# Transposed adjacency product of the hypergraph and GCN layers done per 64-node graph, with the PSUM layout, its readers and the completion counts reworked

A Trainium2 kernel in raw Bass, reviewed for correctness before it was run.

## The reference

~~~python
import numpy as np
import jax
import jax.numpy as jnp
def _softmax(x, axis=-1):
    return jax.nn.softmax(x, axis=axis)
def _gelu(x):
    return jax.nn.gelu(x, approximate=True)
def _silu(x):
    return jax.nn.silu(x)
def _sigmoid(x):
    return jax.nn.sigmoid(x)
def _layernorm(x, axis=-1, eps=1e-5):
    m = jnp.mean(x, axis=axis, keepdims=True)
    v = jnp.var(x, axis=axis, keepdims=True)
    return (x - m) / jnp.sqrt(v + eps)
def _scatter_add(tgt, idx, src, axis=0):
    return tgt.at[idx].add(src)
def _segment_sum(src, seg, n):
    return jax.ops.segment_sum(src, seg, n)
kernel_name = 'mk_adj_preln_d4_adj_512_411138'
def setup_inputs(seed: int = 0):
    np.random.seed(seed)
    _w = jnp.asarray
    def _rec_inputs():
        import jax
        import jax.numpy as jnp
        _gk = jax.random.key(seed)
        x = 7.22e-05 + 1 * jax.random.normal(jax.random.fold_in(_gk, 1), (128, 64, 512), jnp.float32)
        _w = (1.0 + jnp.arange(64, dtype=jnp.float32)) ** -0.5
        _w = _w / _w.mean()
        _pij = jnp.clip(0.0625 * _w[:, None] * _w[None, :], 0.0, 1.0)
        _a = jax.random.uniform(jax.random.fold_in(_gk, 2), (128, 64, 64)) < _pij
        _a = jnp.logical_or(_a, jnp.swapaxes(_a, -1, -2))
        _a = jnp.logical_or(_a, jnp.eye(64, dtype=bool))
        _af = _a.astype(jnp.float32)
        _af = _af * jax.random.uniform(jax.random.fold_in(_gk, 3), (128, 64, 64), jnp.float32, 0.05, 1)
        adj = _af
        return x, adj
    x, adj = _rec_inputs()
    def _L0_gnn_setup():
        import jax, jax.numpy as jnp
        import numpy as np
        EPS_LN = 1e-05
        def hypergraph_conv(x, adj, W, b):
            N, C, _ = adj.shape
            H = (adj != 0).astype(x.dtype)
            w = adj.reshape(N, -1)[:, :C]
            xw = jnp.einsum('ncd,hd->nch', x, W)
            Dn = jnp.einsum('nce,ne->nc', H, w)
            Dn = jnp.where(Dn > 0, 1.0 / Dn, 0.0)
            Be = H.sum(axis=1)
            Be = jnp.where(Be > 0, 1.0 / Be, 0.0)
            m = Be[:, :, None] * jnp.einsum('nce,nch->neh', H, xw)
            out = Dn[:, :, None] * jnp.einsum('nce,neh->nch', H, m)
            return out + b
        def layer_norm(x, g, b):
            mu = jnp.mean(x, axis=-1, keepdims=True)
            var = jnp.var(x, axis=-1, keepdims=True)
            return (x - mu) * jax.lax.rsqrt(var + EPS_LN) * g + b
        key = jax.random.key(seed)
        ks = jax.random.split(key, 4)
        N, C, Din, Dh, Dout = (16, 1024, 512, 1024, 512)
        x = jax.random.normal(ks[0], (N, C, Din), dtype=jnp.float32)
        adj = jax.random.uniform(ks[1], (N, C, C), dtype=jnp.float32, minval=0.1, maxval=1.0)
        W1 = jax.random.normal(ks[2], (Dh, Din), dtype=jnp.float32) * (1.0 / np.sqrt(Din))
        b1 = jnp.zeros((Dh,), dtype=jnp.float32)
        gamma = jnp.ones((Dh,), dtype=jnp.float32)
        beta = jnp.zeros((Dh,), dtype=jnp.float32)
        W2 = jax.random.normal(ks[3], (Dout, Dh), dtype=jnp.float32) * (1.0 / np.sqrt(Dh))
        b2 = jnp.zeros((Dout,), dtype=jnp.float32)
        return {'x': x, 'adj': adj, 'W1': W1, 'b1': b1, 'gamma': gamma, 'beta': beta, 'W2': W2, 'b2': b2}
    _L0_gnn_all = _L0_gnn_setup()
    _L0_gnn_in = {k: v for k, v in _L0_gnn_all.items() if k in ('W1', 'b1', 'gamma', 'beta', 'W2', 'b2', )}
    del _L0_gnn_all
    def _L1_gnn_setup():
        import jax, jax.numpy as jnp
        import numpy as np
        B, N, F_IN, F_HID, F_OUT = (32, 1024, 512, 512, 512)
        def _gcn_layer(x, adj, W, b):
            support = jnp.einsum('bnf,fh->bnh', x, W)
            return jnp.einsum('bnm,bmh->bnh', adj, support) + b
        key = jax.random.key(seed)
        ks = jax.random.split(key, 8)
        def xavier(k, fan_in, fan_out):
            bound = float(np.sqrt(6.0 / (fan_in + fan_out)))
            return jax.random.uniform(k, (fan_in, fan_out), jnp.float32, -bound, bound)
        return {'batch_graph': jax.random.normal(ks[0], (B, N, F_IN), jnp.float32), 'adj': jax.random.uniform(ks[1], (B, N, N), jnp.float32), 'W1': xavier(ks[2], F_IN, F_HID), 'b1': jnp.zeros((F_HID,), jnp.float32), 'W2': xavier(ks[3], F_HID, F_HID), 'b2': jnp.zeros((F_HID,), jnp.float32), 'W3': xavier(ks[4], F_HID, F_OUT), 'b3': jnp.zeros((F_OUT,), jnp.float32)}
    _L1_gnn_all = _L1_gnn_setup()
    _L1_gnn_in = {k: v for k, v in _L1_gnn_all.items() if k in ('W1', 'b1', 'W2', 'b2', 'W3', 'b3', )}
    del _L1_gnn_all
    def _L2_gnn_setup():
        import jax, jax.numpy as jnp
        import numpy as np
        B, N, DIN, DOUT, K = (4, 2048, 512, 512, 3)
        key = jax.random.key(seed)
        ks = jax.random.split(key, 8)
        X = jax.random.normal(ks[0], (B, N, DIN), dtype=jnp.float32)
        A = jax.random.uniform(ks[1], (B, N, N), dtype=jnp.float32)
        Wv = jax.random.normal(ks[2], (DIN, DOUT), dtype=jnp.float32) * 0.02
        bv = jax.random.normal(ks[3], (DOUT,), dtype=jnp.float32) * 0.02
        aw = jax.random.normal(ks[4], (2 * DOUT, 1), dtype=jnp.float32) * 0.05
        ab = jax.random.normal(ks[5], (1,), dtype=jnp.float32) * 0.05
        Wk = jax.random.normal(ks[6], (K, DIN, DOUT), dtype=jnp.float32) * 0.02
        bk = jax.random.normal(ks[7], (K, DOUT), dtype=jnp.float32) * 0.02
        return {'X': X, 'A': A, 'Wv': Wv, 'bv': bv, 'aw': aw, 'ab': ab, 'Wk': Wk, 'bk': bk}
    _L2_gnn_all = _L2_gnn_setup()
    _L2_gnn_in = {k: v for k, v in _L2_gnn_all.items() if k in ('Wv', 'bv', 'aw', 'ab', 'Wk', 'bk', )}
    del _L2_gnn_all
    def _L3_gnn_setup():
        import jax, jax.numpy as jnp
        import numpy as np
        EPS = 1e-06
        key = jax.random.key(seed)
        k1, k2, k3 = jax.random.split(key, 3)
        B, N, F, O = (8, 4096, 512, 512)
        x = jax.random.normal(k1, (B, N, F), dtype=jnp.float32)
        adj = jax.random.uniform(k2, (B, N, N), dtype=jnp.float32)
        W = jax.random.normal(k3, (O, 2 * F), dtype=jnp.float32) * (1.0 / np.sqrt(2 * F))
        return {'x': x, 'adj': adj, 'W': W}
    _L3_gnn_all = _L3_gnn_setup()
    _L3_gnn_in = {k: v for k, v in _L3_gnn_all.items() if k in ('W', )}
    del _L3_gnn_all
    return {
        "x": x,
        "adj": adj,
        "L0_gnn_W1": _L0_gnn_in["W1"],
        "L0_gnn_b1": _L0_gnn_in["b1"],
        "L0_gnn_gamma": _L0_gnn_in["gamma"],
        "L0_gnn_beta": _L0_gnn_in["beta"],
        "L0_gnn_W2": _L0_gnn_in["W2"],
        "L0_gnn_b2": _L0_gnn_in["b2"],
        "L1_gnn_W1": _L1_gnn_in["W1"],
        "L1_gnn_b1": _L1_gnn_in["b1"],
        "L1_gnn_W2": _L1_gnn_in["W2"],
        "L1_gnn_b2": _L1_gnn_in["b2"],
        "L1_gnn_W3": _L1_gnn_in["W3"],
        "L1_gnn_b3": _L1_gnn_in["b3"],
        "L2_gnn_Wv": _L2_gnn_in["Wv"],
        "L2_gnn_bv": _L2_gnn_in["bv"],
        "L2_gnn_aw": _L2_gnn_in["aw"],
        "L2_gnn_ab": _L2_gnn_in["ab"],
        "L2_gnn_Wk": _L2_gnn_in["Wk"],
        "L2_gnn_bk": _L2_gnn_in["bk"],
        "L3_gnn_W": _L3_gnn_in["W"],
    }
def reference(x, adj, L0_gnn_W1, L0_gnn_b1, L0_gnn_gamma, L0_gnn_beta, L0_gnn_W2, L0_gnn_b2, L1_gnn_W1, L1_gnn_b1, L1_gnn_W2, L1_gnn_b2, L1_gnn_W3, L1_gnn_b3, L2_gnn_Wv, L2_gnn_bv, L2_gnn_aw, L2_gnn_ab, L2_gnn_Wk, L2_gnn_bk, L3_gnn_W):
    import jax
    import jax.numpy as jnp
    def _L0_gnn_ref(x, adj, W1, b1, gamma, beta, W2, b2):
        import jax, jax.numpy as jnp
        import numpy as np
        EPS_LN = 1e-05
        def hypergraph_conv(x, adj, W, b):
            N, C, _ = adj.shape
            H = (adj != 0).astype(x.dtype)
            w = adj.reshape(N, -1)[:, :C]
            xw = jnp.einsum('ncd,hd->nch', x, W)
            Dn = jnp.einsum('nce,ne->nc', H, w)
            Dn = jnp.where(Dn > 0, 1.0 / Dn, 0.0)
            Be = H.sum(axis=1)
            Be = jnp.where(Be > 0, 1.0 / Be, 0.0)
            m = Be[:, :, None] * jnp.einsum('nce,nch->neh', H, xw)
            out = Dn[:, :, None] * jnp.einsum('nce,neh->nch', H, m)
            return out + b
        def layer_norm(x, g, b):
            mu = jnp.mean(x, axis=-1, keepdims=True)
            var = jnp.var(x, axis=-1, keepdims=True)
            return (x - mu) * jax.lax.rsqrt(var + EPS_LN) * g + b
        h = jax.nn.relu(hypergraph_conv(x, adj, W1, b1))
        h = layer_norm(h, gamma, beta)
        y = hypergraph_conv(h, adj, W2, b2)
        return y + x
    def _L1_gnn_ref(batch_graph, adj, W1, b1, W2, b2, W3, b3):
        import jax, jax.numpy as jnp
        import numpy as np
        B, N, F_IN, F_HID, F_OUT = (32, 1024, 512, 512, 512)
        def _gcn_layer(x, adj, W, b):
            support = jnp.einsum('bnf,fh->bnh', x, W)
            return jnp.einsum('bnm,bmh->bnh', adj, support) + b
        x = jax.nn.relu(_gcn_layer(batch_graph, adj, W1, b1))
        x = jax.nn.relu(_gcn_layer(x, adj, W2, b2))
        out = _gcn_layer(x, adj, W3, b3)
        return out
    def _L2_gnn_ref(X, A, Wv, bv, aw, ab, Wk, bk):
        import jax, jax.numpy as jnp
        import numpy as np
        B, N, DIN, DOUT, K = (4, 2048, 512, 512, 3)
        d = Wv.shape[1]
        Xw = X @ Wv + bv
        sj = Xw @ aw[:d, 0]
        si = Xw @ aw[d:, 0]
        e = jax.nn.leaky_relu(sj[:, None, :] + si[:, :, None] + ab[0], negative_slope=0.2)
        alpha_matrix = A * jnp.exp(e)
        transition = alpha_matrix / (jnp.sum(alpha_matrix, axis=-1, keepdims=True) + 1e-12)
        H = jnp.zeros(X.shape[:-1] + (d,), dtype=X.dtype)
        Xk = X
        for k in range(Wk.shape[0]):
            H = H + Xk @ Wk[k] + bk[k]
            Xk = jnp.einsum('bij,bjd->bid', transition, Xk)
        return jax.nn.relu(H)
    def _L3_gnn_ref(x, adj, W):
        import jax, jax.numpy as jnp
        import numpy as np
        EPS = 1e-06
        deg = jnp.sum(adj, axis=-1, keepdims=True)
        agg = jnp.einsum('bij,bjf->bif', adj, x) / jnp.maximum(deg, EPS)
        cat = jnp.concatenate([x, agg], axis=2)
        out = jnp.einsum('bnf,of->bno', cat, W)
        return jax.nn.relu(out)
    h = jnp.maximum(_layernorm(x, axis=-1), 0.0)
    x = x + _L0_gnn_ref(h, adj, L0_gnn_W1, L0_gnn_b1, L0_gnn_gamma, L0_gnn_beta, L0_gnn_W2, L0_gnn_b2)
    h = jnp.maximum(_layernorm(x, axis=-1), 0.0)
    x = x + _L1_gnn_ref(h, adj, L1_gnn_W1, L1_gnn_b1, L1_gnn_W2, L1_gnn_b2, L1_gnn_W3, L1_gnn_b3)
    h = jnp.maximum(_layernorm(x, axis=-1), 0.0)
    x = x + _L2_gnn_ref(h, adj, L2_gnn_Wv, L2_gnn_bv, L2_gnn_aw, L2_gnn_ab, L2_gnn_Wk, L2_gnn_bk)
    h = jnp.maximum(_layernorm(x, axis=-1), 0.0)
    x = x + _L3_gnn_ref(h, adj, L3_gnn_W)
    return x
_drawn_inputs = setup_inputs
def setup_inputs(seed=0):
    import zlib
    import numpy as np
    out = dict(_drawn_inputs(seed))
    spreads = {'L0_gnn_b1': (0.0, 0.1),
     'L0_gnn_gamma': (1.0, 0.2),
     'L0_gnn_beta': (0.0, 0.1),
     'L0_gnn_b2': (0.0, 0.284),
     'L1_gnn_b1': (0.0, 0.336),
     'L1_gnn_b2': (0.0, 0.8),
     'L1_gnn_b3': (0.0, 2.0)}
    factors = {'L2_gnn_Wv': 8.0,
     'L2_gnn_bv': 64.0,
     'L2_gnn_aw': 8.0,
     'L2_gnn_Wk': 8.0,
     'L2_gnn_bk': 64.0,
     'L3_gnn_W': 8.0}
    for name, (base, spread) in spreads.items():
        noise = np.random.default_rng([zlib.crc32(name.encode()), seed]).standard_normal(out[name].shape)
        drawn = base * np.exp(spread * noise) if base else spread * noise
        out[name] = jnp.asarray(drawn.astype(out[name].dtype))
    for name, factor in factors.items():
        out[name] = (out[name] * factor).astype(out[name].dtype)
    return out
~~~

## The kernel before

This version passed the check below.

Parts that the change does not touch are left out, as marked.

~~~python
from contextlib import ExitStack
import numpy as np
import concourse.bass as bass
from concourse import mybir
P = 128
SLOTS = 4
F32 = mybir.dt.float32
F32R = mybir.dt.float32r
ALU = mybir.AluOpType
ACT = mybir.ActivationFunctionType
AX_X = mybir.AxisListType.X
EPS_LN = 1e-5
EPS_ALPHA = 1e-12
EPS_DEG = 1e-6
LEAK = 0.2
def order_hyper():
    return [
        ("resid", 0), ("resid", 1), ("lin1", 0), ("mid", 0), ("lin1", 1), ("hprep_n", 0), ("mid", 1), ("midnorm", 0),
        ("adj0", 3), ("stats_n", 0), ("adj0hi", 3), ("stats_n", 1), ("midnorm", 1), ("lin1", 2), ("residb", 0),
        ("hprep_n", 1), ("mid", 2), ("resid", 2), ("tra", 0), ("hprep_n", 2), ("norm_n", 0), ("tra", 1), ("resid", 3),
        ("midnorm", 2), ("lin1", 3), ("trb", 0), ("lina", 0), ("residb", 1), ("lina", 1), ("mid", 3), ("residb", 2),
        ("tra", 2), ("trb", 1), ("hprep_n", 3), ("linb", 0), ("midnorm", 3), ("norm_n", 1), ("binc_n", 0), ("trb", 2),
# ... lines 23 to 64 left out
ORDERS = [order_hyper(), order_gcn(), order_diffuse(), order_mean()]
RENAMED = [
# ... lines 67 to 81 left out
LAST = last_groups(ORDERS)
SPLIT_AFTER = [
# ... lines 84 to 88 left out
PLACE = [[0, 1, 2, 3], [4, 5, 0], [3, 2, 1]]
RAW = 4
# ... lines 91 to 99 left out
def graph_stack(nc, x, adj, adj_t, w0a, w0b, gamma_c, b0a, beta_c, b0b, w1, b1, wv_t, bv_c, aw_c, ab, wk, bk, w3_t, out):
    rows, F = x.shape
    N = adj.shape[1]
    HID = w0a.shape[1]
    TILES = rows // P
    GROUPS = TILES // SLOTS
    KB = F // P
    assert 2 * N == P and HID == 2 * F and F == 512 and TILES % SLOTS == 0
    with ExitStack() as ctx:
        def sb(name, shape, dt=F32):
            return ctx.enter_context(nc.sbuf_tensor(name, shape, dt))
        def sem(name):
            return ctx.enter_context(nc.semaphore(name))
# ... lines 113 to 165 left out
        D_SUM, D_POS, D_ZERO, D_SAFE, D_INV, D_OUT, M_SUM, DM_SUM = range(8)
        score = sb("score", [P, 6, SLOTS])
        S_J, S_I, S_IB, S_SUM, S_EPS, S_INV = range(6)
        ps = ctx.enter_context(nc.psum_tensor("ps", [P, SLOTS, 2, F], F32))
# ... lines 170 to 172 left out
        diag_hi, diag_lo = inc_t, binc_lo
        def quarters(ap):
            return ap.rearrange("p k (q n) -> p (k q) n", n=2 * P)
        sum_full = [quarters(vecs[:, 2 * u:2 * u + 2, :]) for u in range(2)]
        sum_hi = [quarters(w_hi[:, 1, 2:4, :]), quarters(w_hi[:, 2, 0:2, :])]
        sum_lo = [quarters(w_lo[:, 1, 2:4, :]), quarters(w_lo[:, 2, 0:2, :])]
        def c11_at(u):
            return wide[:, 2 * u, 0:F]
        def c12_at(u):
            return wide[:, 2 * u + 1, 0:F]
        def c22_at(u):
            return (vj_bc, vi_bc)[u][:]
        def a21_at(u):
            return wide[:, 2 * u + 1, F + P:F + 3 * P]
        def halves(t):
            both = ps[:, t, :, :].rearrange("p a (k h n) -> p (a k) h n", h=2, n=P)
            return both[:, :, 0, :], both[:, :, 1, :]
        def blocks(ap):
            return ap.rearrange("p (k n) -> p k n", n=P)
        aw_spread, beta_spread = blocks(wide[:, 2, :]), blocks(wide[:, 3, :])
        def f32(ap):
            return ap.bitcast(F32)
        x_loaded = [sem(f"x_loaded{t}") for t in range(SLOTS)]
        x_stored = [sem(f"x_stored{t}") for t in range(SLOTS)]
        raw_loaded = [sem(f"raw_loaded{i}") for i in range(RAW)]
        s = sems("", "adj_loaded rows_loaded stats moments deviation norm resid split_hi split_lo "
                     "final raw_hi raw_lo raw_lo_v raw_scaled cols_loaded vec_loaded b1_loaded wv_loaded "
                     "pool_const ready spread spread_used vec_const vec_out aw_sum const_cols const_sum bk_loaded bk_sum")
        s0 = sems("l0_", "inc w_sum w_hi w_lo size binc hyp m_hi d_sum degree dm_sum "
                         "adj0 adj0_hi adj0_left adj0_lo lin1 affine relu2 stats2 moments2 deviation2 "
                         "norm2 tra tra_hi tra_lo lina trb trb_hi trb_lo linb rowb_hi rowb_lo adjb "
                         "res_b res_beta")
# ... lines 205 to 217 left out
        IN_PAIR = {"products": ("p1", "p2", "p6", "p5", "p7", "p3", "p4"), "copied": ("p1", "p6", "p5"),
                   "sums": ("s1", "s2", "s4"), "corners": ("c11", "c22", "c12"), "row_hi": ("a", "b")}
        def wait_pair(eng, done, step, g, u, before=0):
            steps = IN_PAIR[done]
            eng.wait_ge(s3[done], (np_(g, u) - before) * len(steps) - len(steps) + steps.index(step) + 1)
        def target(layer, g, name):
            if not name.endswith("_n"):
# ... lines 225 to 228 left out
        FULL = GROUPS - 1
# ... lines 230 to 237 left out
        BETA0 = 2 * KB
        def wait_split(eng, blocks):
            by_vector = min(blocks, block_end[0]) // 2
            eng.wait_ge(s["raw_lo"], blocks - by_vector)
            if by_vector:
                eng.wait_ge(s["raw_lo_v"], by_vector)
# ... lines 244 to 344 left out
                groups(sp, layer, body)
            for t in range(SLOTS):
                sp.wait_ge(x_stored[t], 16 * 4 * GROUPS)
        @block.tensor
        def _(pe):
            def product(out_ap, lhs_hi, lhs_lo, rhs_hi, rhs_lo, start=True, stop=True, **checks):
                nc.tensor.matmul(out_ap, lhs_hi, rhs_hi, start=start, stop=False, **checks)
                nc.tensor.matmul(out_ap, lhs_hi, rhs_lo, start=False, stop=False, **checks)
                return nc.tensor.matmul(out_ap, lhs_lo, rhs_hi, start=False, stop=stop, **checks)
            def linear(bank, t, place, start=True, stop=True, **checks):
                for k in range(KB):
                    last = product(ps[:, t, bank, :], col_hi[:, t, k * P:(k + 1) * P], col_lo[:, t, k * P:(k + 1) * P],
                                   w_hi[:, place, k, :], w_lo[:, place, k, :],
                                   start=start and k == 0, stop=stop and k == KB - 1, **checks)
                return last
            def mix_transposed(t):
                for k in range(KB):
                    at = ps[:, t, k // 2, (k % 2) * 2 * P:(k % 2 + 1) * 2 * P]
                    nc.tensor.matmul(at, row_hi[:, t, k * P:(k + 1) * P],
                                     adj_both[:, t, :, :].rearrange("p h n -> p (h n)"), start=k % 2 == 0, stop=False,
                                     skip_group_check=True)
                    last = nc.tensor.matmul(at[:, 0:P], row_lo[:, t, k * P:(k + 1) * P], adj_hi[:, t, :],
                                            start=False, stop=True, skip_group_check=True)
                return last
            def seventh(bank, lhs_hi, lhs_lo, op, start=True):
                slot, half = bank
                for j in range(2):
                    place, k = W3_PLACE[op, j]
                    last = product(ps[:, slot, half, :], lhs_hi[:, j * P:(j + 1) * P], lhs_lo[:, j * P:(j + 1) * P],
                                   w_hi[:, place, k, :], w_lo[:, place, k, :], start=start and j == 0, stop=j == 1,
                                   skip_group_check=True)
                return last
            def mix(bank, t, start=True, slot=None):
                return product(ps[:, t if slot is None else slot, bank, :], adj_hi[:, t, :], adj_lo[:, t, :], row_hi[:, t, :], row_lo[:, t, :],
                               start=start)
            def transposes(t, rows):
                for k in range(KB):
                    last = nc.tensor.transpose(ps[:, t, 0, k * P:(k + 1) * P], rows[:, k * P:(k + 1) * P], ident[:])
                return last
            def hyper(g, name, t, i):
                if name == "hyp":
                    pe.wait_ge(s0["binc"], i)
                    if not first(g):
                        pe.wait_ge(s["final"], i - SLOTS)
                    nc.tensor.matmul(ps[:, t, 0, 0:P + 2], inc_t[:, t, :], binc_w[:, t, :], start=True, stop=False)
                    nc.tensor.matmul(ps[:, t, 0, 0:P], inc_t[:, t, :], binc_lo[:, t, :], start=False, stop=True
                                     ).then_inc(s0["hyp"], 1)
                if name == "adj0":
                    pe.wait_ge(s0["d_sum"], i)
                    pe.wait_ge(s["split_lo"], nl(0, g, t))
                    if first(g) and t == SLOTS - 1:
                        pe.wait_ge(s["vec_out"], 2)
                    mix_transposed(t).then_inc(s0["adj0"], 1)
                if name == "lin1":
                    pe.wait_ge(s0["adj0_lo"], i)
                    if first(g):
                        wait_split(pe, BETA0)
                    linear(0, t, PLACE[0][0])
                    linear(1, t, PLACE[0][1]).then_inc(s0["lin1"], 1)
                if name in ("tra", "trb"):
                    pe.wait_ge(s0["norm2"] if name == "tra" else s0["tra_lo"], i)
                    transposes(t, wide[:, t, 0:F] if name == "tra" else wide[:, t, F:HID]).then_inc(s0[name], 1)
                if name == "lina":
                    pe.wait_ge(s0["tra_lo"], i)
                    if first(g):
                        wait_split(pe, block_end[0])
                    linear(1, t, PLACE[0][2], stop=False).then_inc(s0["lina"], 1)
                if name == "linb":
                    pe.wait_ge(s0["trb_lo"], i)
                    linear(1, t, PLACE[0][3], start=False).then_inc(s0["linb"], 1)
                if name == "adjb":
                    pe.wait_ge(s0["rowb_lo"], i)
                    mix(0, t).then_inc(s0["adjb"], 1)
            def gcn(g, name, t, i):
                c = int(name[3])
                if name == "adj0":
                    pe.wait_ge(s["split_lo"], nl(1, g, t))
                    pe.wait_ge(s1["asplit_lo"], i)
                    pe.wait_ge(s["final"], nl(1, g, t) - SLOTS)
                elif name in ("adj1", "adj2"):
                    pe.wait_ge(s1[f"row{c - 1}_lo"], i)
                if name.startswith("adj"):
                    mix_transposed(t).then_inc(s1[name], 1)
                else:
                    pe.wait_ge(s1[f"adj{c}_lo"], i)
                    if c == 0 and first(g):
                        wait_split(pe, block_end[1])
                    if c < 2:
                        pe.wait_ge(s1[f"bias{c}"], i)
                    linear(1, t, PLACE[1][c], start=c == 2, skip_group_check=True).then_inc(s1[name], 1)
            def diffuse(g, name, t, i):
                if name == "tr":
                    pe.wait_ge(s["norm"], nl(2, g, t))
                    if first(g):
                        pe.wait_ge(s1["adj2_lo"], n(FULL, t))
                    transposes(t, normed[:, t, :]).then_inc(s2["tr"], 1)
                if name == "lin2":
                    pe.wait_ge(s2["tr_lo"], i)
# ... lines 443 to 451 left out
                if name == "tt":
                    pe.wait_ge(s2["alpha"], 4 * i)
                    nc.tensor.transpose(ps[:, t, 0, 0:P], edge(t), ident[:]).then_inc(s2["tt"], 1)
                if name == "lin1":
                    pe.wait_ge(s2["tt_lo"], i)
                    linear(0, t, PLACE[2][1], stop=False)
                if name == "adj1":
                    pe.wait_ge(s2["row2_lo"], i)
                    mix(0, t, start=False).then_inc(s2["adj1"], 1)
                if name == "lin0":
                    linear(1, t, PLACE[2][0], stop=False)
                if name == "adj0":
                    pe.wait_ge(s2["row1_lo"], i)
                    mix(1, t, start=False).then_inc(s2["adj0"], 1)
            def mean(g, name, t, i):
                u = t
# ... lines 468 to 477 left out
                if name == "p1":
# ... lines 479 to 482 left out
                    else:
                        pe.wait_ge(s3["rowb_lo"], np_(g, u) - 2)
                    seventh((a, 1), col_hi[:, a, 0:2 * P], col_lo[:, a, 0:2 * P], "B11").then_inc(s3["products"], 1)
                if name == "p2":
                    if first(g):
                        pe.wait_ge(s["final"], nl(3, g, b) - SLOTS)
                    else:
                        pe.wait_ge(s3["mixed"], n(g, a) - SLOTS)
                    seventh((b, 1), col_hi[:, a, 2 * P:F], col_lo[:, a, 2 * P:F], "B21").then_inc(s3["products"], 1)
                if name == "p6":
                    wait_pair(pe, "copied", "p1", g, u)
                    pe.wait_ge(s3["sum_lo"], 2 * np_(g, u) - 1)
                    seventh((a, 1), sum_hi[u][:, 1, :], sum_lo[u][:, 1, :], "T2", start=False).then_inc(s3["products"], 1)
                if name == "p5":
                    wait_pair(pe, "sums", "s4", g, u)
                    seventh((a, 0), sum_hi[u][:, 0, :], sum_lo[u][:, 0, :], "T1").then_inc(s3["products"], 1)
                if name == "p7":
                    wait_pair(pe, "copied", "p6", g, u)
                    pe.wait_ge(s3["sum_lo"], 2 * np_(g, u))
                    seventh((a, 1), sum_hi[u][:, 2, :], sum_lo[u][:, 2, :], "T3", start=False).then_inc(s3["products"], 1)
                if name == "p3":
                    wait_pair(pe, "copied", "p5", g, u)
                    seventh((a, 0), sum_hi[u][:, 3, :], sum_lo[u][:, 3, :], "B22", start=False).then_inc(s3["products"], 1)
                if name == "p4":
                    wait_pair(pe, "corners", "c22", g, u)
                    pe.wait_ge(s3["tr_lo"], n(g, b))
                    seventh((a, 1), col_hi[:, b, 2 * P:F], col_lo[:, b, 2 * P:F], "T4", start=False).then_inc(s3["products"], 1)
                if name == "ag":
                    pe.wait_ge(s3["rowa_lo" if t % 2 == 0 else "rowb_lo"], np_(g, t // 2))
                    pe.wait_ge(s3["asplit_lo"], i)
                    mix(1 - t % 2, t, slot=t | 1).then_inc(s3["ag"], 1)
            WORK = [(hyper, ("hyp", "adj0", "lin1", "tra", "lina", "trb", "linb", "adjb")),
# ... lines 515 to 517 left out
            def body(layer, g, order):
                for name, t in order:
                    L, G = target(layer, g, name)
# ... lines 521 to 523 left out
            pe.wait_ge(s["const_cols"], 1)
            nc.tensor.matmul(ps[:, 1, 1, 0:1], ones[:], cj_tmp, start=True, stop=True).then_inc(s["const_sum"], 1)
            pe.wait_ge(s["spread"], 1)
            pe.wait_ge(s["wv_loaded"], 16 * KB)
            for h in range(2):
                for k in range(KB):
                    last = nc.tensor.matmul(ps[:, 2, h, :], aw_spread[:, h * KB + k, :], x_res[:, k, :],
                                            start=k == 0, stop=k == KB - 1)
            last.then_inc(s["spread_used"], 1)
            pe.wait_ge(s["vec_const"], 1)
            pe.wait_ge(s["vec_out"], 1)
            for t in range(SLOTS):
                hyper(0, "hyp", t, n(0, t))
            def beta_product(blocks_of_beta):
                for j in blocks_of_beta:
                    wait_block(pe, BETA0 + j)
                    nc.tensor.matmul(ps[:, 3, 1, :], beta_spread[:, j, :], raw[:, (BETA0 + j) % RAW, :],
                                     start=j == 0, stop=j == 2 * KB - 1).then_inc(s["spread_used"], 1)
            pe.wait_ge(s["spread"], 2)
            beta_product(range(KB))
# ... lines 544 to 549 left out
        def _(act):
            def relu(out_ap, in_ap):
                return nc.scalar.activation(out_ap, in_ap, ACT.Relu)
            def copy(out_ap, in_ap):
                return nc.scalar.activation(out_ap, in_ap, ACT.Copy)
            def split_weights(b):
# ... lines 556 to 558 left out
                else:
                    wait_block(act, b)
                copy(w_hi[:, place, k, :], raw[:, b % RAW, :]).then_inc(s["raw_hi"], 1)
            def split_w3(step):
                op, j = W3_STEPS[step]
                place, k = W3_PLACE[op, j]
                if step == 0:
                    for c in range(3):
                        act.wait_ge(s1[f"lin{c}"], TILES)
                if op[0] == "T":
                    act.wait_ge(s3["w_made"], j * 4 + int(op[1]))
                else:
                    wait_block(act, block_end[2] + w3_raw(op, step)[0])
                copy(w_hi[:, place, k, :], w3_full(step)).then_inc(s3["w_hi"], 1)
            def normalise(layer, g, t):
                act.wait_ge(s["deviation"], 3 * nl(layer, g, t))
# ... lines 575 to 582 left out
                    act.wait_ge(s2["tr"], i - SLOTS)
                    act.wait_ge(s2["s_i"], i - SLOTS)
                if layer == 3:
                    act.wait_ge(s2["tr"] if first(g) else s3["tr"], n(FULL, t) if first(g) else i - SLOTS)
                if layer == 3 and first(g):
                    act.wait_ge(s2["s_i"], n(FULL, t))
                nc.scalar.activation(normed[:, t, :], x_in[:, t, :], ACT.Relu, bias=shift[:, t:t + 1],
                                     scale=rstd[:, t:t + 1]).then_inc(s["norm"], 1)
            def split(layer, g, t):
                act.wait_ge(s["norm"], nl(layer, g, t))
                if layer == 0 and not first(g):
                    act.wait_ge(s0["adjb"], n(g, t) - SLOTS)
                elif layer == 1 and first(g):
                    act.wait_ge(s0["adjb"], n(FULL, t))
                elif layer == 1:
                    act.wait_ge(s1["adj2"], n(g, t) - SLOTS)
                copy(row_hi[:, t, :], normed[:, t, :]).then_inc(s["split_hi"], 1)
            def hyper(g, name, t, i):
                if name == "norm":
                    normalise(0, g, t)
                if name == "split":
                    split(0, g, t)
                if name == "hyp":
                    act.wait_ge(s0["hyp"], i)
                    if not first(g):
                        act.wait_ge(s0["dm_sum"], g)
                    nc.scalar.activation(adj_hi[:, t, :], ps[:, t, 0, 0:P], ACT.Copy,
                                         accum_out=deg[:, M_SUM, t:t + 1]).then_inc(s0["m_hi"], 1)
                if name == "adj0":
                    act.wait_ge(s0["adj0"], i)
                    copy(blocks(col_hi[:, t, :]), halves(t)[0]).then_inc(s0["adj0_hi"], 1)
                if name in ("tra", "trb"):
                    act.wait_ge(s0[name], i)
                    if name == "trb":
                        act.wait_ge(s0["lina"], i)
                    copy(col_hi[:, t, :], ps[:, t, 0, :]).then_inc(s0[name + "_hi"], 1)
                if name == "linb":
                    act.wait_ge(s0["linb"], i)
                    copy(row_hi[:, t, :], ps[:, t, 1, :]).then_inc(s0["rowb_hi"], 1)
                if name == "lin1":
                    act.wait_ge(s0["affine"], i)
                    relu(wide[:, t, :], wide[:, t, :]).then_inc(s0["relu2"], 1)
                if name == "midnorm":
                    act.wait_ge(s0["deviation2"], 3 * i)
                    nc.scalar.activation(wide[:, t, :], wide[:, t, :], ACT.Identity, bias=shift2[:, t:t + 1],
                                         scale=rstd2[:, t:t + 1]).then_inc(s0["norm2"], 1)
            def gcn(g, name, t, i):
                if name == "norm":
                    normalise(1, g, t)
                if name == "split":
                    split(1, g, t)
                if name == "asplit":
                    act.wait_ge(s["adj_loaded"], 32 * (GROUPS + 1) + 32 * g)
                    if first(g):
                        act.wait_ge(s0["adjb"], n(FULL, t))
                    else:
                        act.wait_ge(s1["adj2"], i - SLOTS)
                    copy(adj_hi[:, t, :], adj_in[:, t, :]).then_inc(s1["asplit_hi"], 1)
                if name in ("adj0", "adj1", "adj2"):
                    act.wait_ge(s1[name], i)
                    copy(blocks(col_hi[:, t, :]), halves(t)[0]).then_inc(s1[name + "_hi"], 1)
                if name in ("bias0", "bias1"):
                    c = int(name[4])
                    act.wait_ge(s1[f"adj{c}_lo"], i)
                    if first(g):
                        act.wait_ge(s["b1_loaded"], 32)
                    copy(ps[:, t, 1, :], b0a_bc[:, c, :]).then_inc(s1[f"bias{c}"], 1)
                if name in ("lin0", "lin1"):
                    c = int(name[3])
                    act.wait_ge(s1[name], i)
                    relu(row_hi[:, t, :], ps[:, t, 1, :]).then_inc(s1[f"row{c}_hi"], 1)
            def diffuse(g, name, t, i):
                if name == "norm":
                    normalise(2, g, t)
                if name == "tr":
                    act.wait_ge(s2["tr"], i)
                    relu(col_hi[:, t, :], ps[:, t, 0, :]).then_inc(s2["tr_hi"], 1)
                if name == "lin2":
                    act.wait_ge(s2["lin2"], i)
                    copy(row_hi[:, t, :], ps[:, t, 1, :]).then_inc(s2["row2_hi"], 1)
                if name == "sj":
                    act.wait_ge(s2["leak"], i)
                    nc.scalar.activation(edge(t), edge(t), ACT.Exp).then_inc(s2["exp"], 1)
                if name == "tt":
                    act.wait_ge(s2["tt"], i)
                    copy(adj_hi[:, t, :], ps[:, t, 0, 0:P]).then_inc(s2["tt_hi"], 1)
                if name == "adj1":
                    act.wait_ge(s2["adj1"], i)
                    copy(row_hi[:, t, :], ps[:, t, 0, :]).then_inc(s2["row1_hi"], 1)
            def mean(g, name, t, i):
                if name == "norm":
# ... lines 674 to 676 left out
                if name == "tr":
                    act.wait_ge(s3["tr"], i)
                    if t % 2 == 0:
                        copy(col_hi[:, t, :], ps[:, t, 0, :]).then_inc(s3["tr_hi"], 1)
                    else:
                        if not first(g):
                            wait_pair(act, "sums", "s4", g, t // 2, 2)
                        copy(a21_at(t // 2), ps[:, t, 0, 0:2 * P])
                        copy(col_hi[:, t, 2 * P:F], ps[:, t, 0, 2 * P:F]).then_inc(s3["tr_hi"], 1)
                if name == "sumsplit":
                    wait_pair(act, "sums", "s2", g, u)
# ... lines 688 to 690 left out
                    else:
                        wait_pair(act, "products", "p3", g, u, 2)
                    copy(sum_hi[u][:, 0:2, :], sum_full[u][:, 0:2, :]).then_inc(s3["sum_hi"], 1)
                    wait_pair(act, "sums", "s4", g, u)
                    copy(sum_hi[u][:, 2:4, :], sum_full[u][:, 2:4, :]).then_inc(s3["sum_hi"], 1)
                if name == "p1":
                    wait_pair(act, "products", "p1", g, u)
                    copy(c11_at(u), ps[:, a, 1, :]).then_inc(s3["copied"], 1)
                if name == "p6":
                    wait_pair(act, "products", "p6", g, u)
                    act.wait_ge(s["final"], nl(3, g, b) - SLOTS)
                    copy(c12_at(u), ps[:, a, 1, :]).then_inc(s3["copied"], 1)
                if name == "s5":
                    wait_pair(act, "products", "p5", g, u)
                    copy(c22_at(u), ps[:, a, 0, :]).then_inc(s3["copied"], 1)
                if name == "c11h":
                    wait_pair(act, "corners", "c11", g, u)
                    copy(row_hi[:, a, :], c11_at(u)).then_inc(s3["row_hi"], 1)
                if name == "c21":
                    wait_pair(act, "products", "p4", g, u)
                    copy(row_hi[:, b, :], ps[:, a, 1, :]).then_inc(s3["row_hi"], 1)
                if name == "fin":
                    act.wait_ge(s3["mixed"], i)
                    at = c22_at(t // 2) if t % 2 else c12_at(t // 2)
                    relu(at, at).then_inc(s3["positive"], 1)
                if name == "asplit":
                    act.wait_ge(s["adj_loaded"], 32 * (3 * GROUPS + 1) + 32 * g)
                    if first(g):
                        act.wait_ge(s2["adj0"], n(FULL, t))
                    else:
                        act.wait_ge(s3["ag"], i - SLOTS)
                    copy(adj_hi[:, t, :], adj_in[:, t, :]).then_inc(s3["asplit_hi"], 1)
            WORK = [hyper, gcn, diffuse, mean]
            def body(layer, g, order):
# ... lines 725 to 739 left out
                for name, t in order:
                    L, G = target(layer, g, name)
# ... lines 742 to 770 left out
                hyper(0, "hyp", t, n(0, t))
            for b in range(BETA0, BETA0 + KB):
                split_weights(b)
            for t in range(SLOTS - 1):
                hyper(0, "adj0", t, n(0, t))
            for b in range(BETA0 + KB, block_end[0]):
                split_weights(b)
            for layer in range(4):
                groups(act, layer, body)
        @block.vector
        def _(dve):
            V = nc.vector
            def lo_of(out_ap, full, hi):
                return V.tensor_tensor(out_ap, full, f32(hi), ALU.subtract)
            def low_part(t, left, left_done, i):
                V.tensor_tensor(blocks(left), halves(t)[0], blocks(f32(col_hi[:, t, :])), ALU.subtract).then_inc(left_done, 1)
                dve.wait_ge(left_done, i)
                return V.tensor_tensor(blocks(col_lo[:, t, :]), halves(t)[1], blocks(left), ALU.add)
            def carry_wait():
                V.memset(consts[:, 3:4], 0.0)
            def statistics(layer, g, t):
                dve.wait_ge(x_loaded[t], 16 * (layer * GROUPS + 1) + 16 * g)
                V.bn_stats(stats[:, t, 0:6], x_in[:, t, :]).then_inc(s["stats"], 1)
                dve.wait_ge(s["stats"], nl(layer, g, t))
                carry_wait()
                V.bn_aggr(moments[:, t, :], stats[:, t, 0:6]).then_inc(s["moments"], 1)
            def hyper(g, name, t, i):
                if name == "stats":
                    statistics(0, g, t)
                if name == "hprep":
                    dve.wait_ge(s["adj_loaded"], 32 * (g + 1))
                    if not first(g):
                        dve.wait_ge(s0["hyp"], i - SLOTS)
                    V.tensor_scalar(inc_t[:, t, :], adj_in[:, t, :], 0.0, 0.0, ALU.not_equal, ALU.add,
                                    accum_out=size[:, 0, t:t + 1]).then_inc(s0["inc"], 1)
                if name == "hprep" and t == SLOTS - 1:
                    if not first(g):
                        dve.wait_ge(s0["hyp"], g * SLOTS)
                    V.tensor_tensor(w_sum[:], adj_in[:, :, 0], adj_in[:, :, N], ALU.add).then_inc(s0["w_sum"], 1)
                    dve.wait_ge(s0["inc"], i)
                    V.tensor_scalar_max(size[:, 1, :], size[:, 0, :], 1.0).then_inc(s0["size"], 1)
# ... lines 812 to 830 left out
                if name == "deg":
# ... lines 832 to 837 left out
                    V.scalar_tensor_tensor(deg[:, D_SAFE, :], deg[:, D_SUM, :], 0.0, deg[:, D_ZERO, :],
                                           ALU.max, ALU.add).then_inc(s0["degree"], 1)
                    dve.wait_ge(s0["degree"], 5 * g + 3)
                    V.reciprocal(deg[:, D_INV, :], deg[:, D_SAFE, :]).then_inc(s0["degree"], 1)
# ... lines 842 to 847 left out
                if name == "adj0hi":
                    dve.wait_ge(s0["adj0_hi"], i)
                    if not first(g):
                        dve.wait_ge(s0["tra"], i - SLOTS)
                    low_part(t, wide[:, t, 0:F], s0["adj0_left"], i).then_inc(s0["adj0_lo"], 1)
                if name in ("tra", "trb"):
                    dve.wait_ge(s0[name + "_hi"], i)
                    lo_of(col_lo[:, t, :], ps[:, t, 0, :], col_hi[:, t, :]).then_inc(s0[name + "_lo"], 1)
                if name == "lin1":
                    dve.wait_ge(s0["lin1"], i)
# ... lines 858 to 861 left out
                    V.scalar_tensor_tensor(wide[:, t, :], ps[:, t, :, :].rearrange("p a f -> p (a f)"),
                                           deg[:, D_OUT, t:t + 1], b0a_bc.rearrange("p a f -> p (a f)"),
                                           ALU.mult, ALU.add).then_inc(s0["affine"], 1)
                if name == "mid":
                    dve.wait_ge(s0["relu2"], i)
# ... lines 867 to 871 left out
                if name == "residb":
                    dve.wait_ge(s0["res_b"], i)
                    dve.wait_ge(s0["dm_sum"], g + 1)
                    V.scalar_tensor_tensor(x_res[:, t, :], beta_bc[:], deg[:, DM_SUM, t:t + 1], x_res[:, t, :],
                                           ALU.mult, ALU.add).then_inc(s0["res_beta"], 1)
                if name == "linb":
                    dve.wait_ge(s0["rowb_hi"], i)
                    lo_of(row_lo[:, t, :], ps[:, t, 1, :], row_hi[:, t, :]).then_inc(s0["rowb_lo"], 1)
                if name == "adjb":
                    dve.wait_ge(s0["adjb"], i)
                    dve.wait_ge(s0["res_beta"], i)
                    V.scalar_tensor_tensor(x_res[:, t, :], ps[:, t, 0, :], deg[:, D_OUT, t:t + 1], x_res[:, t, :],
                                           ALU.mult, ALU.add).then_inc(s["final"], 1)
            def gcn(g, name, t, i):
                if name == "stats":
                    statistics(1, g, t)
                if name in ("adj0hi", "adj1hi", "adj2hi"):
                    dve.wait_ge(s1[name[:4] + "_hi"], i)
                    low_part(t, wide[:, t, F:HID], s1[name[:4] + "_left"], i).then_inc(s1[name[:4] + "_lo"], 1)
                if name in ("lin0hi", "lin1hi"):
                    c = int(name[3])
                    dve.wait_ge(s1[f"row{c}_hi"], i)
                    V.scalar_tensor_tensor(row_lo[:, t, :], ps[:, t, 1, :], 0.0, f32(row_hi[:, t, :]),
                                           ALU.max, ALU.subtract).then_inc(s1[f"row{c}_lo"], 1)
                if name == "lin2":
                    dve.wait_ge(s1[name], i)
                    dve.wait_ge(s["resid"], nl(1, g, t))
                    V.tensor_tensor(x_res[:, t, :], ps[:, t, 1, :], x_res[:, t, :], ALU.add).then_inc(s["final"], 1)
            def diffuse(g, name, t, i):
                if name == "stats":
                    statistics(2, g, t)
                if name == "score":
                    dve.wait_ge(s["norm"], nl(2, g, t))
                    for v, at, done in ((vj_bc, S_J, "s_j"), (vi_bc, S_I, "s_i")):
                        V.scalar_tensor_tensor(scratch, normed[:, t, :], 0.0, v[:], ALU.max, ALU.mult,
                                               accum_out=score[:, at, t:t + 1]).then_inc(s2[done], 1)
                        dve.wait_ge(s2[done], i)
                if name == "tr":
                    dve.wait_ge(s2["tr_hi"], i)
                    V.scalar_tensor_tensor(col_lo[:, t, :], ps[:, t, 0, :], 0.0, f32(col_hi[:, t, :]),
                                           ALU.max, ALU.subtract).then_inc(s2["tr_lo"], 1)
                if name == "diag":
                    dve.wait_ge(s2["s_i"], i)
# ... lines 915 to 923 left out
                if name == "lin2":
                    dve.wait_ge(s2["row2_hi"], i)
                    lo_of(row_lo[:, t, :], ps[:, t, 1, :], row_hi[:, t, :]).then_inc(s2["row2_lo"], 1)
                if name == "sj":
                    dve.wait_ge(s2["sj"], i)
# ... lines 929 to 931 left out
                    V.scalar_tensor_tensor(edge(t), ps[:, t, 0, 0:P], score[:, S_IB, t:t + 1], f32(block_ones[:]),
                                           ALU.add, ALU.mult).then_inc(s2["score"], 1)
                    dve.wait_ge(s2["score"], i)
                    V.scalar_tensor_tensor(edge(t), edge(t), LEAK, edge(t), ALU.mult, ALU.max).then_inc(s2["leak"], 1)
# ... lines 936 to 1012 left out
            WORK = [hyper, gcn, diffuse, mean]
            def body(layer, g, order):
                for name, t in order:
                    L, G = target(layer, g, name)
# ... lines 1017 to 1071 left out
        def _(pool):
            Q = nc.gpsimd
# ... lines 1074 to 1177 left out
            WORK = [hyper, gcn, diffuse, mean]
            def body(layer, g, order):
# ... lines 1180 to 1182 left out
                for name, t in order:
                    L, G = target(layer, g, name)
# ... lines 1185 to 1225 left out
def kernel(x, adj, L0_gnn_W1, L0_gnn_b1, L0_gnn_gamma, L0_gnn_beta, L0_gnn_W2, L0_gnn_b2, L1_gnn_W1, L1_gnn_b1,
# ... lines 1227 to 1250 left out
    ins = {k: nc.dram_tensor(k, v.shape, mybir.dt.from_np(v.dtype), kind="ExternalInput").ap() for k, v in arrays.items()}
    out = nc.dram_tensor("out", arrays["x"].shape, F32, kind="ExternalOutput").ap()
# ... lines 1253 to 1258 left out
~~~

## The change

Each 128-row tile holds two 64-node graphs, so the pair's adjacency is block diagonal and half of every transposed mix multiplies zeros. The change issues one 64-row matmul per graph, reading rows `own` and columns `own`, with graph `h` writing PSUM bank `h` of its slot so that the two halves of the array can work side by side. `halves` and the new `graphs` view put the per-graph results back into the node order of `col_hi` and `col_lo`. Each graph's last matmul signals, so waits on those semaphores count two per tile.

~~~diff
--- before.py
+++ after.py
@@ -184,10 +184,12 @@
             return (vj_bc, vi_bc)[u][:]
         def a21_at(u):
             return wide[:, 2 * u + 1, F + P:F + 3 * P]
         def halves(t):
-            both = ps[:, t, :, :].rearrange("p a (k h n) -> p (a k) h n", h=2, n=P)
-            return both[:, :, 0, :], both[:, :, 1, :]
+            both = ps[:, t, :, :].rearrange("p g (k h n) -> p g k h n", h=2, n=N)
+            return both[:, :, :, 0, :], both[:, :, :, 1, :]
+        def graphs(ap):
+            return ap.rearrange("p (k g n) -> p g k n", g=2, n=N)
         def blocks(ap):
             return ap.rearrange("p (k n) -> p k n", n=P)
         aw_spread, beta_spread = blocks(wide[:, 2, :]), blocks(wide[:, 3, :])
         def f32(ap):
@@ -356,17 +358,21 @@
                     last = product(ps[:, t, bank, :], col_hi[:, t, k * P:(k + 1) * P], col_lo[:, t, k * P:(k + 1) * P],
                                    w_hi[:, place, k, :], w_lo[:, place, k, :],
                                    start=start and k == 0, stop=stop and k == KB - 1, **checks)
                 return last
-            def mix_transposed(t):
+            def mix_transposed(t, done):
                 for k in range(KB):
-                    at = ps[:, t, k // 2, (k % 2) * 2 * P:(k % 2 + 1) * 2 * P]
-                    nc.tensor.matmul(at, row_hi[:, t, k * P:(k + 1) * P],
-                                     adj_both[:, t, :, :].rearrange("p h n -> p (h n)"), start=k % 2 == 0, stop=False,
-                                     skip_group_check=True)
-                    last = nc.tensor.matmul(at[:, 0:P], row_lo[:, t, k * P:(k + 1) * P], adj_hi[:, t, :],
-                                            start=False, stop=True, skip_group_check=True)
-                return last
+                    of = slice(k * P, (k + 1) * P)
+                    for h in range(2):
+                        own = slice(h * N, (h + 1) * N)
+                        nc.tensor.matmul(ps[:, t, h, of], row_hi[own, t, of], adj_both[own, t, :, own],
+                                         start=k == 0, stop=False, skip_group_check=True)
+                    for h in range(2):
+                        own = slice(h * N, (h + 1) * N)
+                        last = nc.tensor.matmul(ps[:, t, h, k * P:k * P + N], row_lo[own, t, of], adj_hi[own, t, own],
+                                                start=False, stop=True, skip_group_check=True)
+                        if k == KB - 1:
+                            last.then_inc(done, 1)
             def seventh(bank, lhs_hi, lhs_lo, op, start=True):
                 slot, half = bank
                 for j in range(2):
                     place, k = W3_PLACE[op, j]
@@ -393,9 +399,9 @@
                     pe.wait_ge(s0["d_sum"], i)
                     pe.wait_ge(s["split_lo"], nl(0, g, t))
                     if first(g) and t == SLOTS - 1:
                         pe.wait_ge(s["vec_out"], 2)
-                    mix_transposed(t).then_inc(s0["adj0"], 1)
+                    mix_transposed(t, s0["adj0"])
                 if name == "lin1":
                     pe.wait_ge(s0["adj0_lo"], i)
                     if first(g):
                         wait_split(pe, BETA0)
@@ -423,9 +429,9 @@
                     pe.wait_ge(s["final"], nl(1, g, t) - SLOTS)
                 elif name in ("adj1", "adj2"):
                     pe.wait_ge(s1[f"row{c - 1}_lo"], i)
                 if name.startswith("adj"):
-                    mix_transposed(t).then_inc(s1[name], 1)
+                    mix_transposed(t, s1[name])
                 else:
                     pe.wait_ge(s1[f"adj{c}_lo"], i)
                     if c == 0 and first(g):
                         wait_split(pe, block_end[1])
@@ -594,9 +600,9 @@
                     act.wait_ge(s0["adjb"], n(g, t) - SLOTS)
                 elif layer == 1 and first(g):
                     act.wait_ge(s0["adjb"], n(FULL, t))
                 elif layer == 1:
-                    act.wait_ge(s1["adj2"], n(g, t) - SLOTS)
+                    act.wait_ge(s1["adj2"], 2 * (n(g, t) - SLOTS))
                 copy(row_hi[:, t, :], normed[:, t, :]).then_inc(s["split_hi"], 1)
             def hyper(g, name, t, i):
                 if name == "norm":
                     normalise(0, g, t)
@@ -608,10 +614,10 @@
                         act.wait_ge(s0["dm_sum"], g)
                     nc.scalar.activation(adj_hi[:, t, :], ps[:, t, 0, 0:P], ACT.Copy,
                                          accum_out=deg[:, M_SUM, t:t + 1]).then_inc(s0["m_hi"], 1)
                 if name == "adj0":
-                    act.wait_ge(s0["adj0"], i)
-                    copy(blocks(col_hi[:, t, :]), halves(t)[0]).then_inc(s0["adj0_hi"], 1)
+                    act.wait_ge(s0["adj0"], 2 * i)
+                    copy(graphs(col_hi[:, t, :]), halves(t)[0]).then_inc(s0["adj0_hi"], 1)
                 if name in ("tra", "trb"):
                     act.wait_ge(s0[name], i)
                     if name == "trb":
                         act.wait_ge(s0["lina"], i)
@@ -635,13 +641,13 @@
                     act.wait_ge(s["adj_loaded"], 32 * (GROUPS + 1) + 32 * g)
                     if first(g):
                         act.wait_ge(s0["adjb"], n(FULL, t))
                     else:
-                        act.wait_ge(s1["adj2"], i - SLOTS)
+                        act.wait_ge(s1["adj2"], 2 * (i - SLOTS))
                     copy(adj_hi[:, t, :], adj_in[:, t, :]).then_inc(s1["asplit_hi"], 1)
                 if name in ("adj0", "adj1", "adj2"):
-                    act.wait_ge(s1[name], i)
-                    copy(blocks(col_hi[:, t, :]), halves(t)[0]).then_inc(s1[name + "_hi"], 1)
+                    act.wait_ge(s1[name], 2 * i)
+                    copy(graphs(col_hi[:, t, :]), halves(t)[0]).then_inc(s1[name + "_hi"], 1)
                 if name in ("bias0", "bias1"):
                     c = int(name[4])
                     act.wait_ge(s1[f"adj{c}_lo"], i)
                     if first(g):
@@ -782,11 +788,11 @@
             V = nc.vector
             def lo_of(out_ap, full, hi):
                 return V.tensor_tensor(out_ap, full, f32(hi), ALU.subtract)
             def low_part(t, left, left_done, i):
-                V.tensor_tensor(blocks(left), halves(t)[0], blocks(f32(col_hi[:, t, :])), ALU.subtract).then_inc(left_done, 1)
+                V.tensor_tensor(graphs(left), halves(t)[0], graphs(f32(col_hi[:, t, :])), ALU.subtract).then_inc(left_done, 1)
                 dve.wait_ge(left_done, i)
-                return V.tensor_tensor(blocks(col_lo[:, t, :]), halves(t)[1], blocks(left), ALU.add)
+                return V.tensor_tensor(graphs(col_lo[:, t, :]), halves(t)[1], graphs(left), ALU.add)
             def carry_wait():
                 V.memset(consts[:, 3:4], 0.0)
             def statistics(layer, g, t):
                 dve.wait_ge(x_loaded[t], 16 * (layer * GROUPS + 1) + 16 * g)
~~~

## The check

The check is the build for the chip, then a run in the instruction-level simulator with its race detector on. The run must end, and the outputs must be finite and agree with the reference within bounds. The ways it can end:

A. it passes
B. a data race: two accesses to the same memory (SBUF, PSUM or DRAM) that nothing orders, a PSUM bank conflict among them
C. a semaphore race: a wait that different increments can meet, or an increment or clear that is not ordered with a wait and can change what the wait sees
D. deadlock or hang: instructions wait on each other for ever, whether the build finds the cycle, the simulator stops, or the run times out
E. NaN or inf turns up in an output or on the way
F. wrong values: finite, but they differ from the reference by more than the check allows
G. a read of memory that was never written or still holds another tile's data, or an access out of bounds
H. the build refuses the kernel: no space, an operand or instruction that the hardware rules do not allow, or a check of the builder such as low-precision accumulation
I. the chip stops the program with an error

## The review, before the run

**Completion counts.** `mix_transposed(t, done)` runs `last.then_inc(done, 1)` at `k == KB - 1` for both values of `h`, so each tile adds 2.
- With 8192 rows there are 64 tiles, and each of `s0["adj0"]` and `s1["adj0"]` to `s1["adj2"]` ends at 128.
- The visible waits all moved to the new unit. ACT `hyper` and `gcn` use `2 * i`, `split` uses `2 * (n(g, t) - SLOTS)`, and `asplit` uses `2 * (i - SLOTS)`.
- `s0["adjb"]`, `s2["adj0"]`, `s2["adj1"]` and `s3["ag"]` come from `mix` and still count one, so their waits are right unchanged.
- `adjN_hi`, `adjN_left` and `adjN_lo` still count one per tile. No wait exceeds what PE supplies, so no hang follows.
- A wait on a raw adj semaphore in the elided code would now pass early. The visible chain gives little reason for one: `split_hi` and `asplit_hi` already carry the reuse of `row_*` and `adj_*`.

**Two row tiles on one semaphore.** `2 * i` is exact if PE increments land in program order. The Trainium skill ("TensorE: Matmul & The Clock Gate") says matmuls start and finish in program order across row groups. A detector that let graph 0 of tile t+1 overtake graph 1 of tile t would object here.

**PSUM banks.** `ps[:, t, h, of]` puts row tile 0 always in bank (t,0) and row tile 1 always in bank (t,1). Different row tiles of one mix therefore never share a bank. The old code also wrote both banks of the slot under the same entry waits (`d_sum`, `final`, `vec_out`), so the footprint against ACT and DVE has not grown.

**Accumulate bits.** `start=k == 0` clears bank `h` once. Blocks k = 1 to 3 find clear bits on disjoint columns and overwrite. The `row_lo` product then adds on columns k*128 to k*128+63, just written by the hi product of the same graph. The old code used the same idiom with two blocks per bank.

**Seeded bias in GCN.** `copy(ps[:, t, 1, :], b0a_bc[:, c, :])` followed by `linear(1, ..., start=c == 2)` needs every bit of bank 1 set. Graph 1 writes 4 × (64 + 64) = 512 columns on 128 partitions, so all are set and the bias survives. This is the rule in the Trainium skill's "PSUM — Partial Sum Buffer".

**Layout.** Bank g, column k*128 + h*64 + n holds feature block k, hi or lo part h, node n of graph g.
- `halves` splits it as `p g (k h n)` with n = 64, giving [128, 2, 4, 64].
- `graphs` maps destination column k*128 + g*64 + n, which is the node order `linear` slices with `k * P:(k + 1) * P`.
- ACT's copy and both instructions of `low_part` use matching shapes. Three free dimensions fit a 3-D operand, and each DVE instruction has one PSUM input.

**Operands.** `row_hi[own, t, of]` and `adj_both[own, t, :, own]` start on the same partition, 0 or 64, with K = 64. The moving operand is [64, 2, 64] against a [128, 128] output. It cannot be flattened, so the builder must compare element counts rather than shapes. The float32r operands with 64-row tiles are the other builder question. M is 128, so no partial column group arises.

**Numerics.** The skipped off-diagonal blocks are zero: `adj_in` holds the pair as a block diagonal, and `inc_t` with `not_equal` 0 keeps that for the hypergraph matrix. The same nonzero products are summed, including the omission of lo × lo.

**Reuse in flight.** `bias` waits `adjN_lo`, the next mix waits `rowN_lo`, and `diffuse` `tr` waits `s1["adj2_lo"]`. All lie downstream of both graphs' completion through ACT's `2 * i`.

**Least trusted place.** The doubled count shared by two row tiles, together with waits outside the shown code. The shape of the moving operand comes next.

Chances: A 0.71, B 0.08, C 0.05, D 0.01, E 0.01, F 0.04, G 0.01, H 0.08, I 0.01.

Forecast: A

## The result

The version passed the check. It also gave the right result on a Trainium2 chip.

## Which parts matter

Each of these was run through the same check:

- the change without its part at lines 612 to 613 (from `act.wait_ge(s0["adj0"], i)`) of the kernel before: failed with a data race ("PsumBankConflict: PSUM bank conflict (core 0): Activation READ(ps) and the earlier PE WRITE(ps) both use PSUM bank 1, partitions 0-31, and nothing orders them: the earlier instruction is PE instruction #37 and engine Activation is only synchronized with PE instructions through #36. Two engines may not access one 2048-byte PSUM bank within the same 32-partition quadrant at the same time, reads included and whether or not their bytes overlap (here partitions 0-127 on PE and 0-127 on Activation): the bank is one single-ported RAM per partition and the hardw")
- the change without its part at lines 639 to 788 (from `act.wait_ge(s1["adj2"], i - SLOTS)`) of the kernel before: failed with a data race ("PsumBankConflict: PSUM bank conflict (core 0): Activation READ(ps) and the earlier PE WRITE(ps) both use PSUM bank 1, partitions 0-31, and nothing orders them: the earlier instruction is PE instruction #4958 and engine Activation is only synchronized with PE instructions through #4957. Two engines may not access one 2048-byte PSUM bank within the same 32-partition quadrant at the same time, reads included and whether or not their bytes overlap (here partitions 0-127 on PE and 0-127 on Activation): the bank is one single-ported RAM per partition and the h")

## Why

**The doubled count decides it.** Graph 0's and graph 1's last matmuls are adjacent: the `row_lo` products for `h` = 0 and 1 at `k == KB - 1`, each with `last.then_inc(done, 1)`. Graph 0 fills half 0 of the slot and graph 1 fills half 1. A reader that waits `i` on tile `i` = 1 is released when graph 0 is done.

Two runs show this. With the part at lines 612 to 613 left out, the hypergraph reader failed on "PSUM bank 1, partitions 0-31", with ACT "only synchronized with PE instructions through #36" and the write at #37. With lines 639 to 788 left out, the same report came at #4958 against #4957. `ps` is [P, SLOTS, 2, F] with 2 KiB per half, so it fills all eight banks and bank 1 is slot 0, half 1. That is graph 1's bank, one instruction past the release. `act.wait_ge(s0["adj0"], 2 * i)` and `act.wait_ge(s1[name], 2 * i)` close it.

**The vector engine follows ACT.** `dve.wait_ge(s0["adj0_hi"], i)` and its GCN twin wait for ACT's copy, which itself waits for both graphs. Those semaphores still count one per tile, so they rightly stayed unscaled.

**Two row tiles, two banks.** `ps[:, t, h, of]` keeps each graph in its own bank. Putting both graphs of a tile into one bank would let different row tiles write one bank and quadrant at once, which the Trainium skill's page "PSUM — Partial Sum Buffer" reports as a collision error or silently wrong sums. That variant was not run.

**Accumulation.** `start=k == 0` clears a bank's bits once. Blocks 1 to 3 land on clear bits and overwrite; each `row_lo` product adds onto columns its own graph has just written. With `start=True` on every `k`, the add for block `k` still follows that block's own write, so those sums would survive. The bits of earlier blocks would be cleared, however, and the GCN linear with `start=False` would then overwrite the seeded bias there (not run).

**Layout.** Column k*128 + h*64 + n of bank g is feature block k, part h, node n. `halves` and `graphs` both yield [128, 2, 4, 64] in that order, so node order survives into `col_hi` and `col_lo`.

Both left-out runs paired `blocks(...)` of shape [128, 4, 128] with `halves` of shape [128, 2, 4, 64], and still got as far as a race report. The build therefore did not refuse that mismatch. A reader left on `blocks` with the right wait would be expected to give wrong values; no run isolates it.

**Dropped products.** Only the blocks between the two graphs are skipped. Correct outputs support their being zero.

**Not settled.** The second run removed several edits together: the `asplit` wait, the GCN readers and `low_part`. Its report proves only the GCN reader's wait. The doubled waits in `split` and `asplit` were not tested alone. ACT is in order and its own `2 * i` read may already cover them, but the schedule needed to tell is left out. Whether a single increment on graph 1's last matmul would have satisfied the detector was also not run.

## On a chip

The result states that this version gave the right values on a Trainium2 chip, so the row-tile bank split and the 64-row float32r operands held there. Nothing shown says whether the simulator models collisions between two row tiles' PSUM writes, so its pass alone would have left that open. No timing is shown, so whether the two graphs' matmuls overlap and gain speed is unknown.

## The review in hindsight

The forecast was right. The deciding step was "each tile adds 2" carried to every visible wait: raw adj semaphores in the new unit, and `adj0_hi`, `adj0_left` and `adj0_lo` left at one per tile. The two left-out runs failed where a reader kept the old unit.

The review also traced row tile `h` to bank (t, `h`) of its slot. That layout of the kernel is why the reports name bank 1, the half that graph 1 fills.

Its doubt that increments from two row tiles might be taken as unordered was answered by the pass. The reports word the order as "through #36", that is, PE instructions in sequence.

One gap: it noted that a raw adj wait left in the elided code "would now pass early", but did not say what that exposes. On the first tile a wait at `i` is met by graph 0 alone and exposes graph 1's bank; on later tiles the increments of earlier tiles already meet it. Its question whether the builder takes a [64, 2, 64] moving operand against a [128, 128] output was answered by the pass. The left-out runs also got past the build with mismatched view shapes, on ACT in both and on the vector engine in the second.

## What to carry to other kernels

When one completion signal becomes two, check that every wait on that semaphore is in the new unit, that the increments come in a fixed order, and whether the semaphores downstream of it still count as before. An unscaled wait can pass early rather than hang; in both left-out runs it exposed the bank that the second signal covers.
When a matmul is split into row tiles, check that tiles which may run at the same time do not write one PSUM bank and quadrant, and do not count on the build to reject a reader whose view has the right element count but the old layout.
